# A change to a kernel

A Trainium2 kernel in raw Bass. Each change is traced through the code before it is run; then its result is given, and at the end why.

## The inputs

From the reference program:

~~~python
kernel_name = 'mk_adaln_attn_ffn_d1_seqx_r8_685fd6'
~~~

The reference program's inputs, by name, type and shape:

~~~text
x: float32 [128, 32, 256]
cond_2048: float32 [128, 256]
L0_cond_W_ih: float32 [256, 768]
L0_cond_W_hh: float32 [256, 768]
L0_cond_b_ih: float32 [768]
L0_cond_b_hh: float32 [768]
L0_attn_Wq: float32 [256, 256]
L0_attn_bq: float32 [256]
L0_attn_Wk: float32 [256, 256]
L0_attn_bk: float32 [256]
L0_attn_Wv: float32 [256, 256]
L0_attn_bv: float32 [256]
L0_attn_Wo: float32 [256, 256]
L0_attn_bo: float32 [256]
L0_cond2_coupling: float32 [256, 256]
L0_cond2_bias: float32 [256]
L0_ffn_w_gate: float32 [832, 256]
L0_ffn_w_up: float32 [832, 256]
L0_ffn_w_down: float32 [256, 832]
~~~

## The kernel

This version passes the check below. Parts that the changes do not touch are left out, as marked.

~~~python
import math
from contextlib import ExitStack
import concourse.bass as bass
from concourse import mybir
F32 = mybir.dt.float32
BF16 = mybir.dt.bfloat16
FP16 = mybir.dt.float16
F32R = mybir.dt.float32r
ALU = mybir.AluOpType
ACT = mybir.ActivationFunctionType
X = mybir.AxisListType.X
T = 32
B = 128
NI = 832
NK = 7
DT = 0.01
EPSILON = 0.08
ALPHA = 0.7
BETA = 0.8
CLAMP = 20.0
HALF = 1536.0
MAGIC = 12582912.0 + 0x6600
TINY = 1e-5
def bulk_units():
    first = [("gi", 0, m) for m in range(6)]
    at_step = []
    for t in range(T):
        n, i = divmod(t, 2)
        here = [("gi", n + 1, 3 * i + m) for m in range(3)] if n < 15 else []
        here += [("qk", n - 1, 2 * i + m) for m in range(2)] if n > 0 else []
        at_step.append(here)
    last = [("qk", 15, i) for i in range(4)]
    number = {u: i for i, u in enumerate(first + sum(at_step, []) + last)}
    return first, at_step, last, number
def build(nc, xT, condT, wih, whh, bih, bhh, wq, wk, wv, wo, bqkvo, coupT, cbias, wgT, wuT, wdT, out):
    c = DT / 2
    K1 = EPSILON * c
    A = K1 * BETA
    SH = ALPHA / BETA
    n2 = 1 - A + A * A
    n3 = 1 - 2 * A * n2
    U = 3 / K1
# ... lines 43 to 50 left out
    with ExitStack() as ctx:
        def sb(name, shape, dt=F32):
            return ctx.enter_context(nc.sbuf_tensor(name, shape, dt))
        def sem(name):
            return ctx.enter_context(nc.semaphore(name))
        PS = ctx.enter_context(nc.psum_tensor("PS", [128, 8, 512], F32))
# ... lines 57 to 67 left out
        ba = sb("ba", [128, 4, 2])
# ... lines 69 to 71 left out
        ones = sb("ones", [128, 128])
        wsum = sb("wsum", [128, 4])
        wmean = sb("wmean", [128, 4])
        wscale = sb("wscale", [128, 4])
        mag = sb("mag", [128, 2])
        big = sb("big", [128, 8256])
# ... lines 78 to 80 left out
        raw = lambda a: a.bitcast(F32R)
# ... lines 82 to 97 left out
        wih_hi, wih_lo = (halves(part[:, 1536 * i:1536 * (i + 1)]) for i in range(2))
        wqk_hi, wqk_lo = (part[:, 3072 + 1024 * i:4096 + 1024 * i].rearrange("p (w k n) -> p w k n", w=2, k=2)
                          for i in range(2))
        x_hi, x_lo = ([halves(part[:, at + 512 * r:at + 512 * (r + 1)]) for r in range(2)] for at in (5120, 6144))
        h_hi, h_lo = ([halves(part[:, at + 512 * r:at + 512 * (r + 1)]) for r in range(2)] for at in (7168, 8192))
        hb = h_s[:, :, :].rearrange("p k (b t) -> p k b t", t=T)
        PR, PN, PZ = PS[:, 0, 0:256], PS[:, 1, 0:256], PS[:, 2, 0:256]
        cut = lambda at, n: halves(part[:, at:at + n])
        v_hi, v_lo = ([cut(at, 1024), cut(at + 2048, 1024)] for at in (0, 1024))
        wv_hi, wv_lo, wo_hi, wo_lo = cut(5120, 512), cut(5632, 512), cut(8192, 512), cut(8704, 512)
        f_hi, f_lo = ([a] * 7 + [b] for a, b in ((cut(6144, 1024), v_hi[0]), (cut(7168, 1024), v_lo[0])))
        Vs = [big[:, 1024 * r:1024 * (r + 1)].rearrange("p (g n) -> p g n", g=4) for r in range(2)]
        PT = [big[:, 2048 + 2048 * r:4096 + 2048 * r].rearrange("p (u n) -> p u n", u=16) for r in range(2)]
        Sc, Sm, Ee, Pn = (big[:, 6144 + 512 * i:6656 + 512 * i].rearrange("p (u n) -> p u n", u=16)
                          for i in range(4))
        mx, sm, ri = (big[:, 8192 + 16 * i:8208 + 16 * i] for i in range(3))
        feats = [PS[:, 5:7, :]] * 7 + [PS[:, 3:5, :]]
        bc = lambda v: v.rearrange("p (u o) -> p u o", o=1).broadcast_to([128, 16, 32])
        quads = [slice(32 * j, 32 * j + 32) for j in range(4)]
        unit = lambda g, hd: (hd % 2) * 8 + g * 2 + hd // 2
        out_bank = lambda i, m: {(5, 1): 2, (6, 1): 0, (7, 0): 1, (7, 1): 2}.get((i, m), 7)
        pos = [0]
        h_all = flat(h_s[:, :, :])
        areas = [h_all[:, 2240:4096], h_all[:, 5888:8192], flat(q_s[:, :, :]), big[:, :]]
        def take(n):
            if pos[0] + n > areas[0].shape[1]:
                areas.pop(0)
                pos[0] = 0
            at = pos[0]
            pos[0] += n
            return areas[0][:, at:at + n]
        coupU = halves(take(512))
        id_q1, id_s2, id_z3 = (take(128) for _ in range(3))
# ... lines 131 to 139 left out
        hf = take(NK * 128)
# ... lines 141 to 165 left out
        ld_b, ld_cond, ld_ba, ld_wqk, ld_wv, ld_cb = (
            sem(n) for n in ("ld_b", "ld_cond", "ld_ba", "ld_wqk", "ld_wv", "ld_cb"))
        ld_wo, ld_coup, ld_wd = sem("ld_wo"), sem("ld_coup"), sem("ld_wd")
        ld_w = [sem("ld_wg"), sem("ld_wu")]
        s_const = sem("s_const")
        s_bg, s_wih, s_wqk, s_x1 = sem("s_bg"), sem("s_wih"), sem("s_wqk"), sem("s_x1")
        s_xhi, s_xlo = sem("s_xhi"), sem("s_xlo")
        s_r, s_n, s_z = sem("s_r"), sem("s_n"), sem("s_z")
        s_ar, s_u, s_v, s_az, s_a, s_h = (sem(n) for n in ("s_ar", "s_u", "s_v", "s_az", "s_a", "s_h"))
        s_sr, s_tn, s_sz, s_so = sem("s_sr"), sem("s_tn"), sem("s_sz"), sem("s_so")
        s_hi, s_hb, s_hlo, s_hlo31 = sem("s_hi"), sem("s_hb"), sem("s_hlo"), sem("s_hlo31")
        s_bulk, s_gi, s_qk, s_qka = sem("s_bulk"), sem("s_gi"), sem("s_qk"), sem("s_qka")
        s_wv, s_vs0, s_wo, s_zero, s_vhi, s_split = (
            sem(n) for n in ("s_wv", "s_vs0", "s_wo", "s_zero", "s_vhi", "s_split"))
        s_S, s_Vp, s_pv, s_o = sem("s_S"), sem("s_Vp"), sem("s_pv"), sem("s_o")
        s_V, s_sc, s_e, s_fhi = sem("s_V"), sem("s_sc"), sem("s_e"), sem("s_fhi")
        s_mx, s_sm, s_sum, s_ri, s_P, s_PT, s_F, s_add = (
            sem(n) for n in ("s_mx", "s_sm", "s_sum", "s_ri", "s_P", "s_PT", "s_F", "s_add"))
        s_wz, s_abs, s_wsum, s_wmean, s_wrec, s_wrnd, s_wtop, s_wq, s_wd = (
            sem(n) for n in ("s_wz", "s_abs", "s_wsum", "s_wmean", "s_wrec", "s_wrnd", "s_wtop", "s_wq", "s_wd"))
        s_q0, s_cb, s_mag, s_cp = sem("s_q0"), sem("s_cb"), sem("s_mag"), sem("s_cp")
        s_x1t, s_x1k, s_dr = sem("s_x1t"), sem("s_x1k"), sem("s_dr")
        s_th, s_sq, s_w, s_ps, s_next, s_seed = (sem(n) for n in ("s_th", "s_sq", "s_w", "s_ps", "s_next", "s_seed"))
        s_t3, s_t4, s_p, s_q = (sem(n) for n in ("s_t3", "s_t4", "s_p", "s_q"))
        s_u3, s_uz, s_v1, s_W3, s_WZ, s_dq, s_t1, s_t2 = (
            sem(n) for n in ("s_u3", "s_uz", "s_v1", "s_W3", "s_WZ", "s_dq", "s_t1", "s_t2"))
# ... lines 192 to 200 left out
        def slot_free(e, u):
            if number[u] >= 5:
                kind, a, b = numbered[number[u] - 5]
                if kind == "gi":
                    e.wait_ge(s_gi, 6 * a + b + 1)
                else:
                    e.wait_ge(s_qk, 4 * a + b + 1)
        bulk_bank = lambda u: PS[:, 3 + number[u] % 5, 0:256]
        def sync(sp):
# ... lines 210 to 224 left out
            sp.dma_start(wcut(whh_s, 1), wcut(kp(whh), 1)).then_inc(ld_whh[1], 16)
            sp.dma_start(ba[:, :, :], bqkvo).then_inc(ld_ba, 16)
            for i, w in enumerate((wq, wk)):
                sp.dma_start(wqk_s[:, i], kp(w)).then_inc(ld_wqk, 16)
# ... lines 229 to 251 left out
        def tensor(pe):
            def bulk_unit(u):
# ... lines 254 to 280 left out
                r.then_inc(s_bulk, 1)
            def keep_warm(bank, n):
                for i in range(n):
                    pe.matmul(PS[:, bank, 0:128], ones[:, :], ones[:, :], start=True, stop=True)
# ... lines 285 to 321 left out
                    r = pe.matmul(bulk_bank(u), raw(wqk_hi[:, w, k, m * 128:(m + 1) * 128]), raw(h_lo[1][:, k, :]),
                                  start=False, stop=k == 1)
                r.then_inc(s_bulk, 1)
            def scores(i):
                if i:
                    pe.wait_ge(s_sc, i)
                else:
                    pe.wait_ge(s_qk, 61)
                    pe.wait_ge(s_qka, 3)
                for g in range(4):
                    for kk in range(2):
                        for j in range(4):
                            at = (4 * i + g) * 128 + 32 * j
                            for a in (0, 64):
                                r = pe.matmul(PS[quads[j], a // 64, (2 * g + kk) * 32:(2 * g + kk + 1) * 32],
                                              q_s[a:a + 64, kk, at:at + 32], k_s[a:a + 64, kk, at:at + 32],
                                              start=True, stop=True)
                r.then_inc(s_S, 1)
            def values(i, hf):
                hi, lo = v_hi[i % 2], v_lo[i % 2]
                if (i, hf) == (0, 0):
                    pe.wait_ge(s_wv, 2)
                    pe.wait_ge(s_vs0, 1)
                    pe.wait_ge(s_qka, 1)
                elif hf == 0:
                    pe.wait_ge(s_split, i)
                if (i, hf) != (0, 0):
                    pe.wait_ge(s_V, 2 * i + hf)
                for g in (2 * hf, 2 * hf + 1):
                    at = slice(g * 128, (g + 1) * 128)
                    passes = [(hi[:, k, at], w[:, k, :]) for w in (wv_lo, wv_hi) for k in range(2)]
                    passes += [(lo[:, k, at], wv_hi[:, k, :]) for k in range(2)]
                    for n, (x, w) in enumerate(passes):
                        if (i, g, n) == (0, 0, 4):
                            pe.wait_ge(s_vs0, 2)
                        r = pe.matmul(PS[:, 4, (g % 2) * 256:(g % 2) * 256 + 256], raw(x), raw(w), start=n == 0,
                                      stop=n == 5)
                r.then_inc(s_Vp, 1)
            def feats_of(i):
                pe.wait_ge(s_V, 2 * i + 2)
                if i == 7:
                    pe.wait_ge(s_sc, 8)
                elif i:
                    pe.wait_ge(s_F, 2 * i)
                pe.wait_ge(s_PT, i + 1)
                for g in range(4):
                    for hd in range(4):
                        a = 64 * (hd % 2)
                        r = pe.matmul(feats[i][a:a + 64, hd // 2, g * 128:(g + 1) * 128], Vs[i % 2][:, g, hd * 64:(hd + 1) * 64],
                                      PT[i % 2][:, unit(g, hd), :], start=True, stop=True)
                r.then_inc(s_pv, 1)
            def weight_sum(w):
                pe.wait_ge(s_abs, w + 1)
                pe.matmul(PS[:, 7, w:w + 1], ones[:, :], wsum[:, w:w + 1], start=True, stop=True).then_inc(s_wsum, 1)
            def project(i, m):
                bank, ms = out_bank(i, m), slice(m * 128, (m + 1) * 128)
                if (i, m) == (0, 0):
                    pe.wait_ge(s_wo, 2)
                elif m == 0 and i in (3, 4, 5):
                    pe.wait_ge(s_wmean, i - 2)
                elif (i, m) == (6, 0):
                    pe.wait_ge(s_add, 11)
                elif (i, m) == (7, 1):
                    pe.wait_ge(s_add, 12)
                elif bank == 7:
                    pe.wait_ge(s_add, 2 * i + m)
                else:
                    pe.wait_ge(s_sc, 8)
                for k in range(2):
                    pe.wait_ge(s_F, 2 * i + k + 1)
                    passes = [(w[:, k, ms], x[:, k, :]) for w, x in ((wo_lo, f_hi[i]), (wo_hi, f_lo[i]), (wo_hi, f_hi[i]))]
                    for n, (w, x) in enumerate(passes):
                        r = pe.matmul(PS[:, bank, :], raw(w), raw(x), start=k == 0 and n == 0, stop=k == 1 and n == 2)
                r.then_inc(s_o, 1)
            for i in range(10):
                if i == 0:
                    values(0, 0)
                if i < 8:
                    scores(i)
                if 1 <= i < 8:
                    values(i, 0)
                if i == 8:
                    feats_of(7)
                if i >= 2:
                    if i in (5, 6, 7):
                        pe.wait_ge(s_add, 2 * (i - 2))
                        weight_sum(i - 5)
                    project(i - 2, 0)
# ... lines 410 to 415 left out
            def add(m, w, x):
                return pe.matmul(PS[:, m, 0:128], w, x, start=False, stop=True, skip_group_check=True)
            def coupled(slot, scale=None, x=None):
                for m in range(2):
                    pe.wait_ge(s_seed, 2 * slot + m + 1)
                    pe.wait_ge(s_th, 2 * slot + 1)
                    add(m, coupU[:, 0, m * 128:(m + 1) * 128], cm(th[slot % 2], 0))
                    pe.wait_ge(s_th, 2 * slot + 2)
                    r = add(m, coupU[:, 1, m * 128:(m + 1) * 128], cm(th[slot % 2], 1))
                    if x is not None:
                        r = add(m, scale, cm(x, m))
                    r.then_inc(s_ps, 1)
            pe.wait_ge(s_add, 13)
            keep_warm(7, 9)
            pe.wait_ge(s_cp, 4)
            for t in range(T):
                if t >= 1:
                    i = t - 1
                    if i:
                        pe.wait_ge(s_qiT, i)
                    for k in range(2):
                        pe.wait_ge(s_q, 2 * i + k + 1)
                        r = pe.transpose(cm(pq, k), cm(qn[t % 2], k), ident[:, :])
                    r.then_inc(s_turnq, 1)
                coupled(4 * t)
                if t == 0:
# ... lines 442 to 487 left out
                if t >= 2:
                    i = t - 2
                    if i == 0:
                        pe.wait_ge(s_add, 16)
                    else:
                        pe.wait_ge(s_x1k, i)
# ... lines 494 to 508 left out
            def turn_middle(i):
                pe.wait_ge(s_hqT, i)
                pe.wait_ge(s_hf, i + 1)
                for k in range(NK):
                    r = pe.transpose(ph[:, k * 128:(k + 1) * 128], low(hf[:, k * 128:(k + 1) * 128]), identh[:, :])
                r.then_inc(s_turnh, 1)
            def down(i, to=po):
                pe.wait_ge(s_hqT, i + 1)
                for k in range(NK):
                    r = pe.matmul(to, hqT[:, k, :], wd_q[:, k, :], start=k == 0, stop=k == NK - 1)
                r.then_inc(s_down, 1)
# ... lines 520 to 573 left out
        def scalar(ac):
            def gi_out(u):
                kind, n, m = u
                if n == 0 and m == 0:
                    ac.wait_ge(s_bg, 2)
                ac.wait_ge(s_bulk, number[u] + 1)
                ac.activation(gi[:, n % 2, m, :], bulk_bank(u), ACT.Identity, bias=bg[:, m:m + 1]).then_inc(s_gi, 1)
            ac.wait_ge(s_const, 1)
            ac.activation(wsum[:, 3:4], ones[:, 0:1], ACT.Sigmoid)
            for u in first:
                gi_out(u)
            for t in range(T):
# ... lines 586 to 598 left out
                ac.wait_ge(s_h, t + 1)
                ac.activation(raw(h_hi[t // 2 % 2][:, :, t % 2 * B:(t % 2 + 1) * B]), hn, ACT.Copy).then_inc(s_hi, 1)
            ac.wait_ge(s_const, 1)
            ac.activation(wsum[:, 3:4], ones[:, 0:1], ACT.Exp)
            ac.wait_ge(s_hb, T)
            ac.activation(raw(v_hi[0]), h_s[:, :, 0:512], ACT.Copy).then_inc(s_vs0, 1)
            for u in (last[0], last[2], last[3]):
                kind, j, i = u
                w, m = divmod(i, 2)
                dst = (q_s, k_s)[w][:, m, :].rearrange("p (b t) -> p t b", t=T)[:, 2 * j:2 * j + 2, :]
                ac.wait_ge(s_bulk, number[u] + 1)
                ac.activation(dst, bulk_bank(u).rearrange("p (t b) -> p t b", t=2), ACT.Identity,
                              bias=ba[:, w, m:m + 1]).then_inc(s_qka, 1)
            def keep_values(i, hf):
                if i >= 2 and hf == 0:
                    ac.wait_ge(s_pv, i - 1)
                ac.wait_ge(s_Vp, 2 * i + hf + 1)
                ac.activation(Vs[i % 2][:, 2 * hf:2 * hf + 2, :].rearrange("p g n -> p (g n)"), PS[:, 4, :],
                              ACT.Copy).then_inc(s_V, 1)
            def keep_scores(i):
                if i:
                    ac.wait_ge(s_sm, i)
                ac.wait_ge(s_S, i + 1)
                ac.activation(Sc.rearrange("p (r u) n -> p r (u n)", r=2), PS[:, 0:2, 0:256], ACT.Copy,
                              scale=0.5).then_inc(s_sc, 1)
            def keep_feats(i):
                if 0 < i < 7:
                    ac.wait_ge(s_o, 2 * i)
                ac.wait_ge(s_pv, i + 1)
                for kk in range(2):
                    ac.activation(raw(f_hi[i][:, kk, :]), feats[i][:, kk, :], ACT.Identity,
                                  bias=ba[:, 2, kk:kk + 1]).then_inc(s_fhi, 1)
            def weight_abs(w):
                ac.wait_ge(ld_wd if w == 2 else ld_w[w], 32 if w == 2 else 16)
                if w == 1:
                    ac.wait_ge(s_Vp, 8)
                if w == 2:
                    ac.wait_ge(s_wz, 1)
                    ac.wait_ge(s_Vp, 10)
                ac.activation(w_dst[w], w_src[w], ACT.Abs, accum_out=wsum[:, w:w + 1]).then_inc(s_abs, 1)
            def weight_round(w):
                if w == 0:
                    ac.wait_ge(s_mag, 1)
                ac.wait_ge(s_wrec, w + 1)
                ac.activation(w_src[w], w_src[w], ACT.Identity, scale=wscale[:, w:w + 1],
                              bias=mag[:, 0:1]).then_inc(s_wrnd, 1)
            for i in range(9):
                if i == 8:
                    keep_feats(7)
                if i < 8:
# ... lines 649 to 662 left out
                    if i == 0:
                        ac.wait_ge(ld_wo, 16)
                        ac.activation(raw(wo_hi), wo_s, ACT.Copy).then_inc(s_wo, 1)
                if 1 <= i < 8:
                    keep_feats(i - 1)
            def drive_block(n, k, a=0, b=512):
                ac.activation(drive[:, n % 2, k, a:b], x_s[:, k, n * 512 + a:n * 512 + b], ACT.Identity,
                              bias=cb[:, k:k + 1], scale=U).then_inc(s_dr, 1)
            def integers(i):
                if i == 0:
                    ac.wait_ge(s_mag, 2)
                ac.wait_ge(s_s1, i + 1)
                ac.activation(qf, pq, ACT.Identity, scale=q_at(i, 4), bias=mag[:, 0:1]).then_inc(s_qf, 1)
            def stage(slot):
                s = slot % 4
# ... lines 678 to 686 left out
                if slot == 0:
                    ac.wait_ge(s_F, 16)
                ac.activation(sqP, src, ACT.Square, scale=math.sqrt(cube[s])).then_inc(s_sq, 1)
            for t in range(T):
                stage(4 * t)
                if t == 0:
                    weight_round(2)
                    ac.wait_ge(s_cb, 1)
                    ac.wait_ge(s_add, 16)
                    for k in range(2):
                        drive_block(0, k, 0, 128)
                    for k in range(2):
                        drive_block(0, k, 128, 512)
                if t >= 3:
                    i = t - 3
                    ac.wait_ge(s_s2, i + 1)
                    ac.activation(hf[:, 0:NI], hN[i % 2], ACT.Identity, scale=h_at(i, 4), bias=mag[:, 0:1]).then_inc(s_hf, 1)
                stage(4 * t + 1)
                if t >= 3:
# ... lines 706 to 730 left out
                if t >= 1:
# ... lines 732 to 734 left out
                    ac.activation(by416(sg), pg, ACT.Silu, scale=q_at(i, 2)).then_inc(s_sg, 1)
            def middle(i, a=0, b=NI):
                ac.wait_ge(s_s2, i + 1)
                ac.activation(hf[:, a:b], hN[i % 2][:, a:b], ACT.Identity, scale=h_at(i, 4),
                              bias=mag[:, 0:1]).then_inc(s_hf, 1)
            def middle_turned(i):
                ac.wait_ge(s_down, i)
                ac.wait_ge(s_turnh, i + 1)
                ac.activation(hqT, ph.rearrange("p (k n) -> p k n", k=NK), ACT.Copy, bias=-HALF).then_inc(s_hqT, 1)
            middle(T - 3)
            ac.wait_ge(s_s1, T)
            ac.activation(qf, pq, ACT.Identity, scale=q_at(T - 1, 4), bias=mag[:, 0:1]).then_inc(s_qf, 1)
            ac.wait_ge(s_turnqi, T)
            ac.activation(qiT, pqi.rearrange("p (k n) -> p k n", k=2), ACT.Copy, bias=-HALF).then_inc(s_qiT, 1)
# ... lines 749 to 764 left out
        def vector(ve):
# ... lines 766 to 769 left out
            for i in range(3):
                ve.wait_ge(ld_wih[i], 16)
            ve.tensor_copy(raw(wih_hi), wih_s).then_inc(s_wih, 1)
            ve.wait_ge(s_wih, 1)
            ve.tensor_tensor(raw(wih_lo), wih_s, wih_hi, ALU.subtract).then_inc(s_wih, 1)
            ve.wait_ge(ld_x0[1], 32)
            ve.tensor_copy(raw(x_hi[1]), x_s[:, :, 256:512]).then_inc(s_x1, 1)
            ve.wait_ge(s_x1, 1)
            ve.tensor_tensor(raw(x_lo[1]), x_s[:, :, 256:512], x_hi[1], ALU.subtract).then_inc(s_x1, 1)
            def qk_out(u):
                kind, j, i = u
                w, m = divmod(i, 2)
                dst = (q_s, k_s)[w][:, m, :].rearrange("p (b t) -> p t b", t=T)[:, 2 * j:2 * j + 2, :]
                if j == 0 and i == 0:
                    ve.wait_ge(ld_ba, 16)
                ve.wait_ge(s_bulk, number[u] + 1)
                ve.tensor_scalar(dst, bulk_bank(u).rearrange("p (t b) -> p t b", t=2), ba[:, w, m:m + 1], None,
                                 ALU.add).then_inc(s_qk, 1)
            for t in range(T):
# ... lines 789 to 793 left out
                if t == 1:
                    ve.wait_ge(ld_wqk, 32)
                    ve.tensor_copy(raw(wqk_hi), wqk_s).then_inc(s_wqk, 1)
                if t in (2, 3):
                    ve.wait_ge(s_wqk, t - 1)
                    ve.tensor_tensor(raw(wqk_lo[:, t - 2]), wqk_s[:, t - 2], wqk_hi[:, t - 2],
                                     ALU.subtract).then_inc(s_wqk, 1)
                if t == T - 2:
                    ve.wait_ge(ld_wv, 16)
                    ve.wait_ge(s_bulk, number["gi", 15, 5] + 1)
                    ve.tensor_copy(raw(wv_hi), wv_s[:, :, :]).then_inc(s_wv, 1)
                if t == T - 1:
                    ve.wait_ge(s_wv, 1)
                    ve.tensor_tensor(raw(wv_lo), wv_s[:, :, :], wv_hi, ALU.subtract).then_inc(s_wv, 1)
                ve.wait_ge(s_gi, 6 * (n + 1))
                ve.wait_ge(s_r, t + 1)
# ... lines 810 to 822 left out
                ve.wait_ge(s_so, t + 1)
                ve.tensor_tensor(g_u, g_u, g_o, ALU.mult).then_inc(s_a, 1)
                if t >= 2:
                    ve.wait_ge(s_hlo, t - 1)
# ... lines 827 to 831 left out
                else:
                    hi, lo = (a[1][:, :, B:2 * B] for a in (h_hi, h_lo))
                    qk_out(qks[0])
                    ve.wait_ge(s_hi, T)
                    ve.tensor_tensor(raw(lo), hn, hi, ALU.subtract).then_inc(s_hlo31, 1)
                    qk_out(qks[1])
                if n < 14:
                    if col == 0 and n % 2 == 0:
                        ve.wait_ge(ld_x[(n + 2) // 2], 32)
                    at = (n + 2) * 256 + col
                    ve.tensor_copy(raw(x_hi[n % 2][:, :, col:col + B]), x_s[:, :, at:at + B]).then_inc(s_xhi, 1)
            ve.wait_ge(s_vs0, 1)
            ve.tensor_tensor(raw(v_lo[0]), h_s[:, :, 0:512], v_hi[0], ALU.subtract).then_inc(s_vs0, 1)
            qk_out(last[1])
            def maximum(i):
                ve.wait_ge(s_sc, i + 1)
                ve.tensor_reduce(mx, Sc, X, ALU.max).then_inc(s_mx, 1)
                if i:
                    ve.wait_ge(s_e, i)
                ve.wait_ge(s_mx, i + 1)
                ve.tensor_tensor(Sm, Sc, bc(mx), ALU.subtract).then_inc(s_sm, 1)
            def normal(i):
                ve.wait_ge(s_e, i + 1)
                ve.tensor_reduce(sm, Ee, X, ALU.add).then_inc(s_sum, 1)
                ve.wait_ge(s_sum, i + 1)
                ve.reciprocal(ri, sm).then_inc(s_ri, 1)
                ve.wait_ge(s_ri, i + 1)
                ve.tensor_tensor(Pn, Ee, bc(ri), ALU.mult).then_inc(s_P, 1)
            def turn(i):
                if i < 2:
                    ve.wait_ge(s_zero, i + 1)
                else:
                    ve.wait_ge(s_pv, i - 1)
                ve.wait_ge(s_P, i + 1)
                for r in quads:
                    o = ve.transpose(PT[i % 2][r, :, r], Pn[r, :, :])
                o.then_inc(s_PT, 1)
            def keep_feats(i):
                for kk in range(2):
                    ve.wait_ge(s_fhi, 2 * i + kk + 1)
                    ve.scalar_tensor_tensor(raw(f_lo[i][:, kk, :]), feats[i][:, kk, :], ba[:, 2, kk:kk + 1],
                                            f_hi[i][:, kk, :], ALU.add, ALU.subtract).then_inc(s_F, 1)
            def residual(i, m):
                xd = x_s[:, m, :].rearrange("p (t b) -> p t b", b=B)[:, :, 16 * i:16 * i + 16]
                ve.wait_ge(s_o, 2 * i + m + 1)
                ve.scalar_tensor_tensor(xd, PS[:, out_bank(i, m), :].rearrange("p (b t) -> p t b", t=T),
                                        ba[:, 3, m:m + 1], xd, ALU.add, ALU.add).then_inc(s_add, 1)
            def weight_mean(w):
                ve.wait_ge(s_wsum, w + 1)
                ve.tensor_scalar(wmean[:, w:w + 1], PS[:, 7, w:w + 1], 1.0 / (NI * 256), TINY, ALU.mult,
                                 ALU.max).then_inc(s_wmean, 1)
            def weight_scale(w):
                ve.wait_ge(s_wmean, w + 1)
                ve.reciprocal(wscale[:, w:w + 1], wmean[:, w:w + 1]).then_inc(s_wrec, 1)
            def weight_top(w, half):
                n = (NK * 128 if w == 2 else NI)
                at = slice(half * n, (half + 1) * n)
                ve.wait_ge(s_wrnd, w + 1)
                ve.tensor_scalar(w_dst[w][:, at], w_src[w][:, at], MAGIC, 1.0, ALU.subtract, ALU.min).then_inc(s_wtop, 1)
            def weight_quant(w):
                ve.wait_ge(s_wtop, 2 * w + 2)
                ve.tensor_scalar(w_dst[w], w_dst[w], -1.0, None, ALU.max).then_inc(s_wd if w == 2 else s_wq, 1)
            def start_values():
                condf = flat(cond[:, :, :])
                ve.wait_ge(s_split, 7)
                ve.wait_ge(s_S, 8)
                ve.tensor_copy(qn[0], condf)
                ve.tensor_scalar(pn[0], condf, SH, U, ALU.subtract, ALU.mult).then_inc(s_q0, 1)
                ve.wait_ge(ld_cb, 16)
                ve.tensor_scalar(cb[:, :], cb[:, :], SH, U, ALU.subtract, ALU.mult).then_inc(s_cb, 1)
                ve.memset(hf[:, NI:NK * 128], MAGIC).then_inc(s_mag, 1)
                ve.memset(wvec, 1.0 / 127.0).then_inc(s_wvec, 1)
                ve.wait_ge(s_wvec, 1)
                ve.tensor_scalar(wvec[:, 1:3], wmean[:, 0:2], 1.0 / 127.0, None, ALU.mult).then_inc(s_wvec, 1)
                ve.tensor_scalar(wvec[:, 4:5], wmean[:, 2:3], 1.0 / 127.0, None, ALU.mult).then_inc(s_wvec, 1)
            for i in range(8):
                if i >= 5:
# ... lines 909 to 911 left out
                if i == 1:
                    ve.wait_ge(s_wo, 1)
                    ve.tensor_tensor(raw(wo_lo), wo_s, wo_hi, ALU.subtract).then_inc(s_wo, 1)
                if 2 <= i < 7:
                    residual(i - 2, 0)
# ... lines 917 to 933 left out
            def seed_1(t):
                if t:
                    ve.wait_ge(s_p, t)
                else:
                    ve.wait_ge(s_add, 16)
                ve.wait_ge(s_dr, drive_done(t))
                for m in range(2):
                    if t:
                        ve.wait_ge(s_next, 8 * t - 1 + m)
                    ve.tensor_tensor(PS[:, m, 0:128], I_at(t)[:, m], cm(pn[t % 2], m), ALU.subtract).then_inc(s_seed, 1)
            def seed_2(t, m):
                ve.wait_ge(s_next, 8 * t + 1 + m)
                ve.scalar_tensor_tensor(PS[:, m, 0:128], cm(pn[t % 2], m), -(1 - A), I_at(t)[:, m], ALU.mult,
                                        ALU.add).then_inc(s_seed, 1)
            def seed_3(t, m):
                ve.wait_ge(s_W3, t + 1)
                ve.wait_ge(s_next, 8 * t + 3 + m)
                ve.scalar_tensor_tensor(PS[:, m, 0:128], cm(qn[t % 2], m), (1 + 2 * A * kap) / (2 * c4), cm(W3, m),
                                        ALU.mult, ALU.add).then_inc(s_seed, 1)
            def seed_4(t):
                ve.wait_ge(s_dq, t + 1)
                ve.wait_ge(s_WZ, t + 1)
                for m in range(2):
                    ve.wait_ge(s_next, 8 * t + 5 + m)
                    ve.scalar_tensor_tensor(PS[:, m, 0:128], cm(dq, m), 1 / c4, cm(WZ, m), ALU.mult,
                                            ALU.add).then_inc(s_seed, 1)
            def cubic(slot, src):
                s = slot % 4
                ve.wait_ge(s_sq, slot + 1)
                ve.scalar_tensor_tensor(w_, sqP, cube[s] * own[s], src, ALU.subtract, ALU.mult).then_inc(s_w, 1)
            def nexts(slot, dst):
                ve.wait_ge(s_w, slot + 1)
                for m in range(2):
                    ve.wait_ge(s_ps, 2 * slot + m + 1)
                    ve.scalar_tensor_tensor(dst(m), PS[:, m, 0:128], of_ps[slot % 4], cm(w_, m), ALU.mult,
                                            ALU.subtract).then_inc(s_next, 1)
            cubic(0, qn[0])
            residual(7, 0)
# ... lines 972 to 974 left out
            for t in range(T):
                q = qn[t % 2]
                def product(i, g):
                    at = slice(g * 416, (g + 1) * 416)
                    ve.scalar_tensor_tensor(hN[i % 2][:, at], pg[:, g], q_at(i, 3), sg[:, at], ALU.mult,
                                            ALU.mult).then_inc(s_hN, 1)
                seed_1(t)
                if t < 2:
# ... lines 983 to 991 left out
                if t >= 1:
                    i = t - 1
                    ve.wait_ge(s_turnq, i + 1)
                    ve.tensor_reduce(q_at(i, 0), pq, X, ALU.max, apply_absolute_value=True).then_inc(s_red, 1)
                nexts(4 * t, lambda m: cm(qs[0], m))
                seed_2(t, 0)
                if t < T - 1:
                    ve.wait_ge(s_t1, t + 1)
                    ve.wait_ge(s_next, 8 * t + 2)
                    ve.scalar_tensor_tensor(t2, t1, horner[1], qs[0], ALU.mult, ALU.add).then_inc(s_t2, 1)
                if t >= 1:
                    ve.wait_ge(s_red, t)
                    if t == 1:
                        ve.wait_ge(s_wvec, 3)
                    ve.scalar_tensor_tensor(q_at(i, 1, 3), wide(q_at(i, 0), 3), TINY, wvec[:, 0:3], ALU.max,
                                            ALU.mult).then_inc(s_tq, 1)
                seed_2(t, 1)
                if t >= 1:
# ... lines 1010 to 1021 left out
                if t >= 2:
                    i = t - 2
                    ve.wait_ge(s_hN, 2 * i + 2)
                    ve.tensor_reduce(h_at(i, 0), hN[i % 2], X, ALU.max, apply_absolute_value=True).then_inc(s_mxh, 1)
                cubic(4 * t + 2, qs[1])
                nexts(4 * t + 2, lambda m: cm(qs[2], m))
                seed_4(t)
                if t >= 2:
                    ve.wait_ge(s_mxh, i + 1)
                    ve.scalar_tensor_tensor(h_at(i, 1, 2), wide(h_at(i, 0), 2), TINY, wvec[:, 3:5], ALU.max,
                                            ALU.mult).then_inc(s_thh, 1)
                if t < T - 1:
                    ve.wait_ge(s_t2, t + 1)
                    ve.wait_ge(s_next, 8 * t + 4)
                    ve.scalar_tensor_tensor(t3, t2, horner[2], qs[1], ALU.mult, ALU.add).then_inc(s_t3, 1)
                cubic(4 * t + 3, qs[2])
                if t < T - 1:
                    ve.wait_ge(s_t3, t + 1)
                    ve.wait_ge(s_next, 8 * t + 6)
                    ve.scalar_tensor_tensor(t4, t3, horner[3], qs[2], ALU.mult, ALU.add).then_inc(s_t4, 1)
                if t >= 2:
                    ve.wait_ge(s_thh, i + 1)
# ... lines 1044 to 1049 left out
            def middle_scale(i):
                ve.wait_ge(s_hN, 2 * i + 2)
                ve.tensor_reduce(h_at(i, 0), hN[i % 2], X, ALU.max, apply_absolute_value=True).then_inc(s_mxh, 1)
                ve.wait_ge(s_mxh, i + 1)
                ve.scalar_tensor_tensor(h_at(i, 1, 2), wide(h_at(i, 0), 2), TINY, wvec[:, 3:5], ALU.max,
                                        ALU.mult).then_inc(s_thh, 1)
                ve.wait_ge(s_thh, i + 1)
                ve.reciprocal(h_at(i, 4), h_at(i, 1)).then_inc(s_s2, 1)
            def put_out(i, down, x1):
                ve.wait_ge(s_down, i + 1)
                ve.wait_ge(s_st[i % 2], 16 * (i // 2))
                ve.scalar_tensor_tensor(ob[i % 2], down, h_at(i, 2), x1, ALU.mult, ALU.add).then_inc(s_outv, 1)
            i = T - 1
            ve.wait_ge(s_turnq, T)
            ve.tensor_reduce(q_at(i, 0), pq, X, ALU.max, apply_absolute_value=True).then_inc(s_red, 1)
            ve.wait_ge(s_red, T)
            ve.scalar_tensor_tensor(q_at(i, 1, 3), wide(q_at(i, 0), 3), TINY, wvec[:, 0:3], ALU.max,
                                    ALU.mult).then_inc(s_tq, 1)
            ve.wait_ge(s_tq, T)
            ve.reciprocal(q_at(i, 4), q_at(i, 1)).then_inc(s_s1, 1)
# ... lines 1070 to 1085 left out
            ve.tensor_scalar(hqT[:, 4:NK], z_ph.rearrange("p (k n) -> p k n", k=3), HALF, None,
                             ALU.subtract).then_inc(s_hqTv, 1)
            ve.wait_ge(s_x1v, 1)
            put_out(T - 3, po, x1z[:, 0])
# ... lines 1090 to 1094 left out
            ve.tensor_scalar(hqT[:, 4:NK], z_ph.rearrange("p (k n) -> p k n", k=3), HALF, None,
                             ALU.subtract).then_inc(s_hqTv, 1)
            put_out(T - 1, z_po, x1z[:, 2])
        def gpsimd(po_):
            po_.memset(ones[:, :], 1.0).then_inc(s_const, 1)
            po_.memset(ident[:, :], 0.0).then_inc(s_const, 1)
            po_.wait_ge(s_const, 2)
# ... lines 1102 to 1105 left out
            for t in range(T):
# ... lines 1107 to 1110 left out
                po_.tensor_copy(hb[:, :, :, t], hn).then_inc(s_hb, 1)
                if t < T - 1:
                    po_.wait_ge(s_hi, t + 1)
                    po_.tensor_tensor(raw(lo), hn, hi, ALU.subtract).then_inc(s_hlo, 1)
                if n < 14:
                    at = (n + 2) * 256 + col
                    po_.wait_ge(s_xhi, t + 1)
                    po_.tensor_tensor(raw(x_lo[n % 2][:, :, col:col + B]), x_s[:, :, at:at + B],
                                      x_hi[n % 2][:, :, col:col + B], ALU.subtract).then_inc(s_xlo, 1)
            po_.wait_ge(s_hlo31, 1)
            po_.wait_ge(s_hlo, T - 1)
            po_.wait_ge(s_hb, T)
            for r in range(2):
                po_.memset(PT[r][:, :, :], 0.0).then_inc(s_zero, 1)
            for i in range(9):
                if i < 7:
                    src, hi, lo = h_s[:, :, (i + 1) * 512:(i + 2) * 512], v_hi[(i + 1) % 2], v_lo[(i + 1) % 2]
                    if i:
                        po_.wait_ge(s_Vp, 2 * i)
                        po_.wait_ge(s_P, i)
                    po_.tensor_copy(raw(hi), src).then_inc(s_vhi, 1)
                    if i == 0:
                        po_.wait_ge(s_bulk, number[last[-1]] + 1)
                    po_.wait_ge(s_vhi, i + 1)
                    po_.tensor_tensor(raw(lo), src, hi, ALU.subtract).then_inc(s_split, 1)
                if i == 8:
                    po_.wait_ge(ld_coup, 16)
                    po_.wait_ge(s_Vp, 16)
                    po_.wait_ge(s_P, 8)
                    po_.tensor_scalar(coupU, coup, U, 0.0, ALU.mult, ALU.add).then_inc(s_cp, 1)
                    for dst, f in ((id_q1, (1 - kap) / c4), (id_s2, -kap / c4), (id_z3, (2 - 2 * kap) / c4)):
                        po_.tensor_scalar(dst, ident[:, :], f, 0.0, ALU.mult, ALU.add).then_inc(s_cp, 1)
            for t in range(T):
                p, q = pn[t % 2], qn[t % 2]
# ... lines 1145 to 1148 left out
                if t < T - 1:
                    po_.tensor_scalar(v1, p, horner[0], 0.0, ALU.mult, ALU.add).then_inc(s_v1, 1)
                if t:
                    po_.wait_ge(s_seed, 8 * t + 2)
                po_.tensor_scalar(uz, p, -n3, 0.0, ALU.mult, ALU.add).then_inc(s_uz, 1)
                po_.tensor_scalar(u3, p, -n2, 0.0, ALU.mult, ALU.add).then_inc(s_u3, 1)
                if t < T - 1:
                    if t:
# ... lines 1157 to 1174 left out
                po_.wait_ge(s_next, 8 * t + 2)
                po_.tensor_tensor(dq, qs[0], q, ALU.subtract).then_inc(s_dq, 1)
                if t < T - 1:
                    po_.wait_ge(s_t4, t + 1)
# ... lines 1179 to 1191 left out
def kernel(x, cond_2048, L0_cond_W_ih, L0_cond_W_hh, L0_cond_b_ih, L0_cond_b_hh, L0_attn_Wq, L0_attn_bq,
# ... lines 1193 to 1198 left out
    def cols(b):
        return np.asarray(b).reshape(-1, 128).T
# ... lines 1201 to 1213 left out
    args = [nc.dram_tensor(k, v.shape, mb.dt.from_np(v.dtype), kind="ExternalInput").ap() for k, v in arrays.items()]
    out = nc.dram_tensor("out", (128, 32, 256), mb.dt.float32, kind="ExternalOutput").ap()
# ... lines 1216 to 1219 left out
~~~

## The check

Each version is built for the chip and then run in the instruction-level simulator with its race detector on. The run must end, and the outputs must be finite and agree with the reference within bounds. A version can fail by a data race, a semaphore race, a deadlock, NaN or inf, wrong values, a read of memory that it has not written, or a refusal by the build. The simulator fills memory that was never written with NaN and refuses most reads of bytes that still belong to an earlier tile.

## Change 1, to the kernel above

~~~diff
--- before.py
+++ after.py
@@ -107,15 +107,17 @@
         wv_hi, wv_lo, wo_hi, wo_lo = cut(5120, 512), cut(5632, 512), cut(8192, 512), cut(8704, 512)
         f_hi, f_lo = ([a] * 7 + [b] for a, b in ((cut(6144, 1024), v_hi[0]), (cut(7168, 1024), v_lo[0])))
         Vs = [big[:, 1024 * r:1024 * (r + 1)].rearrange("p (g n) -> p g n", g=4) for r in range(2)]
-        PT = [big[:, 2048 + 2048 * r:4096 + 2048 * r].rearrange("p (u n) -> p u n", u=16) for r in range(2)]
+        PT = [big[:, 2048 + 512 * r:2560 + 512 * r] for r in range(2)]
         Sc, Sm, Ee, Pn = (big[:, 6144 + 512 * i:6656 + 512 * i].rearrange("p (u n) -> p u n", u=16)
                           for i in range(4))
         mx, sm, ri = (big[:, 8192 + 16 * i:8208 + 16 * i] for i in range(3))
-        feats = [PS[:, 5:7, :]] * 7 + [PS[:, 3:5, :]]
+        fb = lambda a, n: PS[:, a:a + n, :].rearrange("p b (h n) -> p (b h) n", h=2)
+        feats = [PS[:, 4:8, 0:256]] * 7 + [fb(1, 2)]
+        of_g = lambda a, g: a.rearrange("p (j g t) -> p g j t", j=4, g=4)[:, g]
         bc = lambda v: v.rearrange("p (u o) -> p u o", o=1).broadcast_to([128, 16, 32])
         quads = [slice(32 * j, 32 * j + 32) for j in range(4)]
         unit = lambda g, hd: (hd % 2) * 8 + g * 2 + hd // 2
-        out_bank = lambda i, m: {(5, 1): 2, (6, 1): 0, (7, 0): 1, (7, 1): 2}.get((i, m), 7)
+        out_bank = lambda i, m: {(5, 1): 0, (6, 1): 5, (7, 0): 6, (7, 1): 7}.get((i, m), 3)
         pos = [0]
         h_all = flat(h_s[:, :, :])
         areas = [h_all[:, 2240:4096], h_all[:, 5888:8192], flat(q_s[:, :, :]), big[:, :]]
@@ -175,8 +177,8 @@
         s_sr, s_tn, s_sz, s_so = sem("s_sr"), sem("s_tn"), sem("s_sz"), sem("s_so")
         s_hi, s_hb, s_hlo, s_hlo31 = sem("s_hi"), sem("s_hb"), sem("s_hlo"), sem("s_hlo31")
         s_bulk, s_gi, s_qk, s_qka = sem("s_bulk"), sem("s_gi"), sem("s_qk"), sem("s_qka")
-        s_wv, s_vs0, s_wo, s_zero, s_vhi, s_split = (
-            sem(n) for n in ("s_wv", "s_vs0", "s_wo", "s_zero", "s_vhi", "s_split"))
+        s_wv, s_vs0, s_wo, s_vhi, s_split = (
+            sem(n) for n in ("s_wv", "s_vs0", "s_wo", "s_vhi", "s_split"))
         s_S, s_Vp, s_pv, s_o = sem("s_S"), sem("s_Vp"), sem("s_pv"), sem("s_o")
         s_V, s_sc, s_e, s_fhi = sem("s_V"), sem("s_sc"), sem("s_e"), sem("s_fhi")
         s_mx, s_sm, s_sum, s_ri, s_P, s_PT, s_F, s_add = (
@@ -331,7 +333,7 @@
                 for g in range(4):
                     for kk in range(2):
                         for j in range(4):
-                            at = (4 * i + g) * 128 + 32 * j
+                            at = (16 * i + 4 * j + g) * T
                             for a in (0, 64):
                                 r = pe.matmul(PS[quads[j], a // 64, (2 * g + kk) * 32:(2 * g + kk + 1) * 32],
                                               q_s[a:a + 64, kk, at:at + 32], k_s[a:a + 64, kk, at:at + 32],
@@ -342,19 +344,17 @@
                 if (i, hf) == (0, 0):
                     pe.wait_ge(s_wv, 2)
                     pe.wait_ge(s_vs0, 1)
-                    pe.wait_ge(s_qka, 1)
                 elif hf == 0:
                     pe.wait_ge(s_split, i)
                 if (i, hf) != (0, 0):
                     pe.wait_ge(s_V, 2 * i + hf)
                 for g in (2 * hf, 2 * hf + 1):
-                    at = slice(g * 128, (g + 1) * 128)
-                    passes = [(hi[:, k, at], w[:, k, :]) for w in (wv_lo, wv_hi) for k in range(2)]
-                    passes += [(lo[:, k, at], wv_hi[:, k, :]) for k in range(2)]
+                    passes = [(of_g(hi[:, k, :], g), w[:, k, :]) for w in (wv_lo, wv_hi) for k in range(2)]
+                    passes += [(of_g(lo[:, k, :], g), wv_hi[:, k, :]) for k in range(2)]
                     for n, (x, w) in enumerate(passes):
                         if (i, g, n) == (0, 0, 4):
                             pe.wait_ge(s_vs0, 2)
-                        r = pe.matmul(PS[:, 4, (g % 2) * 256:(g % 2) * 256 + 256], raw(x), raw(w), start=n == 0,
+                        r = pe.matmul(PS[:, 2, (g % 2) * 256:(g % 2) * 256 + 256], raw(x), raw(w), start=n == 0,
                                       stop=n == 5)
                 r.then_inc(s_Vp, 1)
             def feats_of(i):
@@ -364,15 +364,22 @@
                 elif i:
                     pe.wait_ge(s_F, 2 * i)
                 pe.wait_ge(s_PT, i + 1)
-                for g in range(4):
-                    for hd in range(4):
-                        a = 64 * (hd % 2)
-                        r = pe.matmul(feats[i][a:a + 64, hd // 2, g * 128:(g + 1) * 128], Vs[i % 2][:, g, hd * 64:(hd + 1) * 64],
-                                      PT[i % 2][:, unit(g, hd), :], start=True, stop=True)
+                for js in ((0, 2), (1, 3)) if i == 7 else ((0, 1, 2, 3),):
+                    if js == (1, 3):
+                        pe.matmul(feats[7][:, 1, 0:128], ones[:, :], ones[:, :], start=True, stop=True)
+                    for g in range(4):
+                        for kk in range(2):
+                            for j in js:
+                                for a in (0, 64):
+                                    hd = 2 * kk + a // 64
+                                    r = pe.matmul(feats[i][a:a + 64, j, (4 * kk + g) * T:(4 * kk + g + 1) * T],
+                                                  Vs[i % 2][quads[j], g, hd * 64:(hd + 1) * 64],
+                                                  PT[i % 2][quads[j], unit(g, hd) * T:(unit(g, hd) + 1) * T],
+                                                  start=True, stop=True)
                 r.then_inc(s_pv, 1)
             def weight_sum(w):
                 pe.wait_ge(s_abs, w + 1)
-                pe.matmul(PS[:, 7, w:w + 1], ones[:, :], wsum[:, w:w + 1], start=True, stop=True).then_inc(s_wsum, 1)
+                pe.matmul(PS[:, 3, w:w + 1], ones[:, :], wsum[:, w:w + 1], start=True, stop=True).then_inc(s_wsum, 1)
             def project(i, m):
                 bank, ms = out_bank(i, m), slice(m * 128, (m + 1) * 128)
                 if (i, m) == (0, 0):
@@ -381,11 +388,11 @@
                     pe.wait_ge(s_wmean, i - 2)
                 elif (i, m) == (6, 0):
                     pe.wait_ge(s_add, 11)
-                elif (i, m) == (7, 1):
-                    pe.wait_ge(s_add, 12)
-                elif bank == 7:
+                elif (i, m) == (6, 1):
+                    pe.wait_ge(s_F, 14)
+                elif bank == 3:
                     pe.wait_ge(s_add, 2 * i + m)
-                else:
+                elif i == 5:
                     pe.wait_ge(s_sc, 8)
                 for k in range(2):
                     pe.wait_ge(s_F, 2 * i + k + 1)
@@ -426,7 +433,7 @@
                         r = add(m, scale, cm(x, m))
                     r.then_inc(s_ps, 1)
             pe.wait_ge(s_add, 13)
-            keep_warm(7, 9)
+            keep_warm(3, 9)
             pe.wait_ge(s_cp, 4)
             for t in range(T):
                 if t >= 1:
@@ -613,7 +620,7 @@
                 if i >= 2 and hf == 0:
                     ac.wait_ge(s_pv, i - 1)
                 ac.wait_ge(s_Vp, 2 * i + hf + 1)
-                ac.activation(Vs[i % 2][:, 2 * hf:2 * hf + 2, :].rearrange("p g n -> p (g n)"), PS[:, 4, :],
+                ac.activation(Vs[i % 2][:, 2 * hf:2 * hf + 2, :].rearrange("p g n -> p (g n)"), PS[:, 2, :],
                               ACT.Copy).then_inc(s_V, 1)
             def keep_scores(i):
                 if i:
@@ -626,7 +633,8 @@
                     ac.wait_ge(s_o, 2 * i)
                 ac.wait_ge(s_pv, i + 1)
                 for kk in range(2):
-                    ac.activation(raw(f_hi[i][:, kk, :]), feats[i][:, kk, :], ACT.Identity,
+                    ac.activation(raw(f_hi[i][:, kk, :]).rearrange("p (j n) -> p j n", j=4),
+                                  feats[i][:, :, kk * 128:(kk + 1) * 128], ACT.Identity,
                                   bias=ba[:, 2, kk:kk + 1]).then_inc(s_fhi, 1)
             def weight_abs(w):
                 ac.wait_ge(ld_wd if w == 2 else ld_w[w], 32 if w == 2 else 16)
@@ -858,19 +866,17 @@
                 ve.wait_ge(s_ri, i + 1)
                 ve.tensor_tensor(Pn, Ee, bc(ri), ALU.mult).then_inc(s_P, 1)
             def turn(i):
-                if i < 2:
-                    ve.wait_ge(s_zero, i + 1)
-                else:
+                if i >= 2:
                     ve.wait_ge(s_pv, i - 1)
                 ve.wait_ge(s_P, i + 1)
-                for r in quads:
-                    o = ve.transpose(PT[i % 2][r, :, r], Pn[r, :, :])
-                o.then_inc(s_PT, 1)
+                ve.transpose(PT[i % 2], Pn.rearrange("p u n -> p (u n)")).then_inc(s_PT, 1)
             def keep_feats(i):
+                by_j = lambda a: a.rearrange("p (j n) -> p j n", j=4)
+                ve.wait_ge(s_fhi, 2 * i + 2)
                 for kk in range(2):
-                    ve.wait_ge(s_fhi, 2 * i + kk + 1)
-                    ve.scalar_tensor_tensor(raw(f_lo[i][:, kk, :]), feats[i][:, kk, :], ba[:, 2, kk:kk + 1],
-                                            f_hi[i][:, kk, :], ALU.add, ALU.subtract).then_inc(s_F, 1)
+                    ve.scalar_tensor_tensor(by_j(raw(f_lo[i][:, kk, :])), feats[i][:, :, kk * 128:(kk + 1) * 128],
+                                            ba[:, 2, kk:kk + 1], by_j(f_hi[i][:, kk, :]), ALU.add,
+                                            ALU.subtract).then_inc(s_F, 1)
             def residual(i, m):
                 xd = x_s[:, m, :].rearrange("p (t b) -> p t b", b=B)[:, :, 16 * i:16 * i + 16]
                 ve.wait_ge(s_o, 2 * i + m + 1)
@@ -878,7 +884,7 @@
                                         ba[:, 3, m:m + 1], xd, ALU.add, ALU.add).then_inc(s_add, 1)
             def weight_mean(w):
                 ve.wait_ge(s_wsum, w + 1)
-                ve.tensor_scalar(wmean[:, w:w + 1], PS[:, 7, w:w + 1], 1.0 / (NI * 256), TINY, ALU.mult,
+                ve.tensor_scalar(wmean[:, w:w + 1], PS[:, 3, w:w + 1], 1.0 / (NI * 256), TINY, ALU.mult,
                                  ALU.max).then_inc(s_wmean, 1)
             def weight_scale(w):
                 ve.wait_ge(s_wmean, w + 1)
@@ -1120,8 +1126,6 @@
             po_.wait_ge(s_hlo31, 1)
             po_.wait_ge(s_hlo, T - 1)
             po_.wait_ge(s_hb, T)
-            for r in range(2):
-                po_.memset(PT[r][:, :, :], 0.0).then_inc(s_zero, 1)
             for i in range(9):
                 if i < 7:
                     src, hi, lo = h_s[:, :, (i + 1) * 512:(i + 2) * 512], v_hi[(i + 1) % 2], v_lo[(i + 1) % 2]
~~~

### Trace

1. The hunks, in order.
 - Views: PT becomes two [128,512] slices, big 2048:2560 and 2560:3072. feats becomes four 256-column pieces, banks 4 to 7 for i<7 and halves of banks 1 and 2 for i=7. `of_g` is new. out_bank becomes 3 by default, with (5,1):0, (6,1):5, (7,0):6, (7,1):7.
 - Semaphores: s_zero is removed.
 - scores: batch 16i+4j+g replaces 16i+4g+j.
 - values: `pe.wait_ge(s_qka, 1)` goes, the stationary operand goes through of_g, and bank 4 becomes bank 2.
 - feats_of: K=32 row tiles, one per j; for i=7 a two-part order with a full matmul between.
 - weight_sum, weight_mean and keep_warm: bank 7 becomes bank 3. project gets new waits.
 - keep_values reads bank 2; both keep_feats read by j; the vector one waits for s_fhi 2i+2.
 - turn: one [128,512] transpose. gpsimd: the PT memsets go.

2. Does the index algebra hold? Scores put query t of batch 16i+4j+g on partition 32j+t, unit u = (a//64)*8+2g+kk. Pn has the same layout. The 32×32 block transpose leaves block (j,u) in place, so PT[32j+n, 32u+t] = P. In values, of_g splits 512 columns as (j g t) and fixes g, so output partition 32j+t is batch 4j+g, and Vs[32j+t, g] agrees. With hd = 2kk+a//64, unit(g,hd) = (a//64)*8+2g+kk, matching scores.

3. Does the output order survive? feats_of writes piece j, columns (4kk+g)*32. keep_feats reads `feats[i][:, :, kk*128:(kk+1)*128]` into f_hi viewed as (j n), giving column 128j+32g+t, which is batch 4j+g in natural order. residual unpacks "(b t)" with 16 batches from 16i, so the values stay right for i=0, 3 and 7 alike.

4. Without the zero fill, is any PT byte read unwritten? The old block-diagonal form needed zeros off the diagonal. Now each matmul contracts only its 32 partitions, and the transpose writes all 512 columns of all 128 partitions before s_PT. No unwritten read remains.

5. Removed s_zero wait: it also carried gpsimd's waits on s_hlo31, s_hlo 31 and s_hb 32 to the vector engine. turn(0) now waits s_P 1, behind s_e, s_sc 1 and s_S 1, and scores(0) waits `s_qk, 61` and `s_qka, 3`. Scalar's s_vs0 follows `ac.wait_ge(s_hb, T)` and vector waits on it before last[1], so gpsimd's last copy is ordered too. The hlo waits inside bulk_unit are partly unseen, but the final units consume h_lo. The three gpsimd waits themselves stay in front of the v_hi[1] split.

6. Removed s_qka 1 wait: it freed bank 4 from bulk unit 156. Bank 2 now needs PZ of step 31 to be finished. values(0,0) waits s_vs0 1, raised by scalar after s_hb 32, which follows the last hn, a product of z. The gate's read of PZ precedes that. Bank 2 is free.

7. Are banks 3 to 7 clear of bulk? There are 6+90+60+4 = 160 units; 156 to 159 sit in banks 4 to 7 and 155 in bank 3. scores(0) waits s_qk 61 and s_qka 3, which cover all five, and feats_of(0) and project(0,0) come later on the PE.

8. Row tiles: can two meet in one bank? The Trainium skill's PSUM page says row tiles writing one bank at once collide. For i<7, j has bank 4+j to itself. For i=7 the order is j=0 in bank 1 and j=2 in bank 2, then the ones matmul on all 128 rows into bank 1 columns 256:384, then j=1 and j=3. The full-array matmul overlaps rows of both groups, so it sits between 0 and 1 and between 2 and 3; the TensorE page says matmuls start and complete in program order. Its columns are overwritten by j=1 with start=True, kk and g covering all 256. Every matmul here is its own start/stop group, so cleared bits cost no partial sum. Start partitions 0/32/64/96 are the legal tile rows, and columns start at 0 or 64.

9. Two readers on one bank: the old kk pieces were in different banks, whereas now both kk span all four pieces. Vector waits `s_fhi, 2*i + 2`, after both scalar reads, so no overlap. The next feats_of waits s_F 2i, and scalar's second activation needs nothing from vector, so no cycle forms.

10. Projection banks.
 - (0,1) waits s_add 1; (1,0) waits s_add 2. In the middle, weight_sum at i=5 waits s_add 6, writes bank 3, and project(3,0) waits s_wmean 1.
 - (5,1) takes bank 0 after `elif i == 5: s_sc 8`, and scores(7) precedes it on the PE by the printed order.
 - (6,0) takes bank 3 after s_add 11, the read of (5,0).
 - (6,1) in bank 5 waits s_F 14, both reads of feats 6. (7,0) and (7,1) in banks 6 and 7 follow that wait in PE order.
 - feats_of(7) takes banks 1 and 2 after s_V 16 and s_sc 8.
The lines placing values(i,1), feats_of(i-1) and project(i-2,1) are left out; their waits fit the printed ones.

11. The later phase: seed_1(0) writes banks 0 and 1 after s_add 16, and coupled(0) waits s_seed, so PE's later uses of banks 5 to 7 follow every residual. keep_warm(3,9) follows s_add 13, the read of (6,0) in bank 3. One write is earlier: stage(0) writes sqP after only s_F 16. Could sqP share a bank with keep_warm or with residuals 14 to 16? Its definition is left out. If it is PSUM in bank 4, feats 6 there is finished by s_F 14. In bank 3, keep_warm could overlap it; in 5 or 6, a project output could. The new map uses 5, 6 and 7 and leaves 4 empty, which suits bank 4, but no printed line settles it.

12. Operand forms: the stationary of_g view is [128,4,32], 128 columns with step 1 inside; the Trainium skill does not forbid several free dims. The DVE transpose has both dims divisible by 32. scalar_tensor_tensor has one PSUM input. `p b (h n) -> p (b h) n` merges strides 512 and 256 evenly. fp32 and F32R use is as declared before.

13. Another reuse question: PT[1] now lies at 2560:3072, formerly PT[0]'s space. A late buffer taken from big there, released after feats_of(6) alone, would clash with feats_of(7). The printed late writers take their buffers from the h_s and q_s areas, which stand before big in `areas`, so nothing printed clashes.

14. Weighing: index, bank and semaphore traces close. The riskiest new access is feats_of(7), with two row tiles per bank, closed by the `ones` matmul between `(0, 2)` and `(1, 3)`. The main residue is sqP's unseen bank, where a conflict would be a data race. The forecast is a pass.

Verdict before the run: it passes the check (chance of passing: 77 in 100).

### Result

The version was refused by the build.

~~~text
AssertionError: matmul: the stationary operand (lhsT) lowers to [[9216, 128], [128, 4], [1, 32]], which must be a [K, M] pattern with exactly one free dimension (got 3 dims including the partition dim); slice or rearrange lhsT so its free dims merge (the compiler back end: "RHS AP can only have one free dimension")
  line 1220, in kernel: build(nc, *args, out)
  line 1191, in build: block.tensor(tensor)
  line 405, in tensor: values(0, 0)
  line 357, in values: r = pe.matmul(PS[:, 2, (g % 2) * 256:(g % 2) * 256 + 256], raw(x), raw(w), start=n == 0,
~~~

## Trying a fix

The message names the stationary operand of `values(0, 0)`: `[[9216, 128], [128, 4], [1, 32]]` is 128 partitions, then four blocks 128 elements apart, then 32 elements. `of_g` takes batches g, 4+g, 8+g and 12+g, so its two free dims cannot merge, and one is the limit. Step 12 of the trace had passed this operand. The hi and lo passes both have the slip. A repair can give one contiguous run of 128 columns, which holds batches 4g to 4g+3, so partition group j carries batch 4g+j. `scores` must choose the same batches. Bank piece j of `feats` then holds batches j, 4+j, 8+j and 12+j, and both `keep_feats` can place them at column 128g+32j. Doing that one g at a time keeps every operand at two free dims. The row tiles, banks and single transpose stay.

~~~diff
--- before.py
+++ after.py
@@ -114,5 +114,4 @@
         fb = lambda a, n: PS[:, a:a + n, :].rearrange("p b (h n) -> p (b h) n", h=2)
         feats = [PS[:, 4:8, 0:256]] * 7 + [fb(1, 2)]
-        of_g = lambda a, g: a.rearrange("p (j g t) -> p g j t", j=4, g=4)[:, g]
         bc = lambda v: v.rearrange("p (u o) -> p u o", o=1).broadcast_to([128, 16, 32])
         quads = [slice(32 * j, 32 * j + 32) for j in range(4)]
@@ -334,5 +333,5 @@
                     for kk in range(2):
                         for j in range(4):
-                            at = (16 * i + 4 * j + g) * T
+                            at = (4 * i + g) * 128 + 32 * j
                             for a in (0, 64):
                                 r = pe.matmul(PS[quads[j], a // 64, (2 * g + kk) * 32:(2 * g + kk + 1) * 32],
@@ -350,6 +349,7 @@
                     pe.wait_ge(s_V, 2 * i + hf)
                 for g in (2 * hf, 2 * hf + 1):
-                    passes = [(of_g(hi[:, k, :], g), w[:, k, :]) for w in (wv_lo, wv_hi) for k in range(2)]
-                    passes += [(of_g(lo[:, k, :], g), wv_hi[:, k, :]) for k in range(2)]
+                    at = slice(g * 128, (g + 1) * 128)
+                    passes = [(hi[:, k, at], w[:, k, :]) for w in (wv_lo, wv_hi) for k in range(2)]
+                    passes += [(lo[:, k, at], wv_hi[:, k, :]) for k in range(2)]
                     for n, (x, w) in enumerate(passes):
                         if (i, g, n) == (0, 0, 4):
@@ -634,7 +634,9 @@
                 ac.wait_ge(s_pv, i + 1)
                 for kk in range(2):
-                    ac.activation(raw(f_hi[i][:, kk, :]).rearrange("p (j n) -> p j n", j=4),
-                                  feats[i][:, :, kk * 128:(kk + 1) * 128], ACT.Identity,
-                                  bias=ba[:, 2, kk:kk + 1]).then_inc(s_fhi, 1)
+                    for g in range(4):
+                        r = ac.activation(raw(f_hi[i][:, kk, g * 128:(g + 1) * 128]).rearrange("p (j n) -> p j n", j=4),
+                                          feats[i][:, :, (4 * kk + g) * T:(4 * kk + g + 1) * T], ACT.Identity,
+                                          bias=ba[:, 2, kk:kk + 1])
+                    r.then_inc(s_fhi, 1)
             def weight_abs(w):
                 ac.wait_ge(ld_wd if w == 2 else ld_w[w], 32 if w == 2 else 16)
@@ -875,7 +877,11 @@
                 ve.wait_ge(s_fhi, 2 * i + 2)
                 for kk in range(2):
-                    ve.scalar_tensor_tensor(by_j(raw(f_lo[i][:, kk, :])), feats[i][:, :, kk * 128:(kk + 1) * 128],
-                                            ba[:, 2, kk:kk + 1], by_j(f_hi[i][:, kk, :]), ALU.add,
-                                            ALU.subtract).then_inc(s_F, 1)
+                    for g in range(4):
+                        at = slice(g * 128, (g + 1) * 128)
+                        r = ve.scalar_tensor_tensor(by_j(raw(f_lo[i][:, kk, at])),
+                                                    feats[i][:, :, (4 * kk + g) * T:(4 * kk + g + 1) * T],
+                                                    ba[:, 2, kk:kk + 1], by_j(f_hi[i][:, kk, at]), ALU.add,
+                                                    ALU.subtract)
+                    r.then_inc(s_F, 1)
             def residual(i, m):
                 xd = x_s[:, m, :].rearrange("p (t b) -> p t b", b=B)[:, :, 16 * i:16 * i + 16]
~~~

Each stationary view is again a plain slice of 128 columns. Scores, values and features agree on batch 4g+j, and f returns to natural order, so projection and residual need no change. Each group of four copies raises its semaphore once, on the last, so the counts stay. The new risk is that this rests on in-order completion within an engine. Faults hidden behind the refusal remain possible, chiefly the wide transpose, the two row-tile groups of `feats_of(7)` and the unseen bank of `sqP`. Chance of passing: 77 in 100.

The patched version failed with a data race.

~~~text
PsumBankConflict: PSUM bank conflict (core 0): PE WRITE(PS) and the earlier PE WRITE(PS) both use PSUM bank 1, partitions 0-31, and nothing orders them: the earlier instruction is PE instruction #2595 and engine PE is only synchronized with PE instructions through #2496. PSUM collision: two Tensor Engine matmuls from different row tiles (stationary operands at SBUF partitions 0 and 32, tiling mode 32x64) write the same PSUM bank quadrant (partitions 0-63 and 0-63) without ordering. The PE array runs different row tiles of one tiling mode concurrently; on trn2 this is NRT error 1004 (PSUM_COLLISION) at 4 or more fp32 columns per matmul and silently wrong sums at 1-2 columns. Order the two with a semaphore wait, or put them on different banks. (neuron-cc's scheduler fences such pairs, in a pass concourse does not run; Tile serializes the accesses to each PSUM bank.)
[cut]
~~~

### A second try, on top of the first

The build refusal is gone, so the first cause was right. A second fault it had hidden now shows. The message sets row tiles at stationary partitions 0 and 32, mode 32x64, against each other in bank 1. In `feats_of(7)`, `fb(1, 2)` puts pieces j=0 and j=1 in bank 1, and j=2 and j=3 in bank 2. The order `(0, 2)`, then `(1, 3)` has only the `ones` matmul between, with no wait, and PE is known to be synchronized only through #2496. Step 8 of the trace took that matmul as a fence. A repair needs a completion wait or an explicit drain between the parts, or different banks. The last matmul of part one raises a new semaphore and PE waits for it, which covers both banks. The other iterations give each j its own bank. The `ones` matmul then has no purpose and goes.

~~~diff
--- before.py
+++ after.py
@@ -177,6 +177,6 @@
         s_hi, s_hb, s_hlo, s_hlo31 = sem("s_hi"), sem("s_hb"), sem("s_hlo"), sem("s_hlo31")
         s_bulk, s_gi, s_qk, s_qka = sem("s_bulk"), sem("s_gi"), sem("s_qk"), sem("s_qka")
-        s_wv, s_vs0, s_wo, s_vhi, s_split = (
-            sem(n) for n in ("s_wv", "s_vs0", "s_wo", "s_vhi", "s_split"))
+        s_wv, s_vs0, s_wo, s_vhi, s_split, s_rows = (
+            sem(n) for n in ("s_wv", "s_vs0", "s_wo", "s_vhi", "s_split", "s_rows"))
         s_S, s_Vp, s_pv, s_o = sem("s_S"), sem("s_Vp"), sem("s_pv"), sem("s_o")
         s_V, s_sc, s_e, s_fhi = sem("s_V"), sem("s_sc"), sem("s_e"), sem("s_fhi")
@@ -367,5 +367,6 @@
                 for js in ((0, 2), (1, 3)) if i == 7 else ((0, 1, 2, 3),):
                     if js == (1, 3):
-                        pe.matmul(feats[7][:, 1, 0:128], ones[:, :], ones[:, :], start=True, stop=True)
+                        r.then_inc(s_rows, 1)
+                        pe.wait_ge(s_rows, 1)
                     for g in range(4):
                         for kk in range(2):
~~~

The last matmul of part one completes after all its predecessors, so the wait orders j=0 before j=1 in bank 1 and j=2 before j=3 in bank 2. The increment precedes its own wait and depends on nothing later, so no deadlock arises. The new semaphore takes the place of the removed `s_zero`, so the count is that of the original kernel. Left over are the unseen bank of `sqP` and the reuse of banks 5 to 7 in the tail. Chance of passing: 79 in 100.

The patched version passed the check.

The run of the first patch already took the stationary slice past the build. The last version differs from it only in the `s_rows` wait and the removed `ones` matmul, and its pass also confirms the batch map. The patched version was not run on a chip. Both faults are cured, and no printed place still needs mending. The patch gives up the `4j+g` batch order, and each `keep_feats` now issues eight instructions in place of two.

## Why change 1 failed

Two rules decide the case. The first comes from the build's message: a stationary operand is a `[K, M]` pattern with exactly one free dimension. Before the change, `hi[:, k, at]` and `lo[:, k, at]` were 128 adjacent columns, which met it.

The second was hidden behind the refusal. The Trainium skill's PSUM page says that different row tiles must not access one bank at the same time, and that software has to synchronize them. Starting and completing in program order does not keep two matmuls apart, since row tiles of one mode overlap in the array. The `ones` matmul is in the same queue and supplies no wait.

Before the change, `feats_of` contracted all 128 partitions against the zero-filled block-diagonal `PT`, so it had no row tiles that could meet.

On a chip. The build refuses this version, so no program exists and nothing reaches a chip.

The trace in hindsight. Step 12 went wrong. It formed the right shape, "the stationary of_g view is [128,4,32]", and closed it with "the Trainium skill does not forbid several free dims", an absence of a rule. That a stationary operand may be any view was assumed without checking.

Other stationary operands printed in matmuls, `q_s[a:a + 64, kk, at:at + 32]`, `w[:, k, ms]` and `Vs[i % 2][quads[j], g, hd * 64:(hd + 1) * 64]`, have one free dim. The TensorE page's fast-weight-load row speaks of a single column step, which two unmergeable dims cannot have. It is a hint, not the rule.

Step 8 went wrong too. It named the right hazard and then closed it with program order and a full-array matmul; the second run refused exactly that pair. The question to ask was which semaphore wait stands between the two parts. Step 14 carried both errors on when it called the bank trace and `feats_of(7)` closed and forecast a pass. The index algebra of steps 2 and 3 holds. The bank of `sqP`, left open in step 11, raised no conflict in the patched version.

To carry over. When a change turns a matmul's stationary operand from a plain slice into a rearranged view, write out its steps and counts and check that the free dims merge into one; if they do not, the build's one-free-dimension rule for lhsT refuses it (`perf_mode=DoubleRow`, with its 3D pattern, apart). When different row tiles of one tiling mode write the same bank and 32-partition quadrant, give each its own bank or put a semaphore wait or an explicit drain between them; queue order and a matmul in between are not enough for the race detector.
